# Two residual layers with per-sequence low-rank adapters and routed experts

A Trainium2 kernel in raw Bass, and a series of changes to it. Each change is traced through the code, then its result is given.

The kernel runs 64 sequences of 64 tokens in eight steps of eight sequences, with one instruction stream per engine. SP loads and gathers into the two `xraw` buffers, `b0raw` and `abraw`, and stores each step's result. ACT copies fp32 data into high parts, DVE and Pool subtract to get low parts, and PE multiplies the pairs and transposes, into eight PSUM banks in all; DVE also masks, takes the softmax sums and adds the result into `xraw`. During setup the quarters of `xraw` serve as `slots` for raw weights. In the steps, semaphores, most with targets that grow with the step number `g`, order the hand-overs between engines.

## The inputs

The reference program's inputs, by name, type and shape:

~~~text
x: float32 [64, 64, 1024]
itok_B_3_7: int32 [64]
itok_B_4_50: int32 [64]
L0_cond_A: float32 [8, 1024, 16]
L0_cond_B: float32 [8, 16, 1024]
L0_ffn_W_base: float32 [1024, 1024]
L0_ffn_b_base: float32 [1024]
L0_ffn_lora_A: float32 [16, 8, 1024]
L0_ffn_lora_B: float32 [16, 1024, 8]
L0_ffn_router_W: float32 [16, 1024]
L0_ffn_router_b: float32 [16]
L0_ffn_domain_prior: float32 [16]
L0_ffn_active: int32 [4]
L1_cond_A: float32 [64, 1024, 16]
L1_cond_B: float32 [64, 16, 1024]
L1_ffn_W: float32 [1024, 1024]
L1_ffn_b: float32 [1024]
L1_ffn_A: float32 [4, 8, 1024]
L1_ffn_Bm: float32 [4, 1024, 8]
L1_ffn_Wr: float32 [4, 1024]
~~~

## The kernel

This version passes the check below.

~~~python
from contextlib import ExitStack
import concourse.bass as bass
from concourse import mybir
F32 = mybir.dt.float32
F32R = mybir.dt.float32r
BF16 = mybir.dt.bfloat16
I32 = mybir.dt.int32
ALU = mybir.AluOpType
ACT = mybir.ActivationFunctionType
AX = mybir.AxisListType
P = 128
D = 1024
KT = D // P
SEQS = 64
LEN = 64
RANK = 16
GROUP = 8
STEPS = SEQS // GROUP
TOK = GROUP * LEN
HALF = TOK // 2
HSEQ = GROUP // 2
HR_ = HSEQ * RANK
ADAPT0 = 8
EXP = 4
ER = 8
LR = EXP * ER
FC = EXP * (ER + 1)
HC = P + LR + 2
CH = 4
KC = KT // CH
TT = TOK // P
SLOT = KT * RANK
PACK = KT * (2 * ER + 1) + 2
SLOTS = 2 * CH
SPARE = SLOTS - 1
WRING = 3
WIDE = D + FC
WIDE_PARTS = ((slice(0, 384), 0), (slice(768, WIDE), 1), (slice(384, 768), 2))
F_PART = 1
F_AT = D - 768
QUARTERS = (2, 3, 0, 1)
EPS = 1e-12
L1ROWS = (slice(0, HR_), slice(HR_, P))
L0ROWS = (slice(HR_, P), slice(0, HR_))
E0ROWS = (slice(HR_, HR_ + LR), slice(0, LR))
E1ROWS = (slice(HR_ + LR, P), slice(LR, 2 * LR))
def two_layer_adapter_lora(nc, x_in, id0_row, all_ids, a0, b0_tab, ab1_tab, w0, w1, exp0, exp0_rows,
                           exp1_in, exp1_rows, bias, identity, marks, out):
    with ExitStack() as ctx:
        def sb(name, shape, dt=F32):
            return ctx.enter_context(nc.sbuf_tensor(name, shape, dt))
        def split(name, shape):
            return sb(name + "_hi", shape, F32R), sb(name + "_lo", shape, F32R)
        def sem(name):
            return ctx.enter_context(nc.semaphore(name))
        def bank(name):
            return ctx.enter_context(nc.psum_tensor(name, [P, 512], F32))
        xraw = [sb(f"xraw{i}", [P, KT, TOK]) for i in range(2)]
        slots = [t[:, KC * i:KC * (i + 1), :].rearrange("p k t -> p (k t)") for t in xraw for i in range(CH)]
        xs = split("xs", [P, KT, HALF])
        abraw = sb("abraw", [P, GROUP, 2, SLOT])
        b0raw = sb("b0raw", [P, GROUP, SLOT])
        bst = split("bst", [P, KT, 4, HR_])
        a1s = split("a1s", [P, KT, GROUP * RANK])
        w1s = split("w1s", [P, KT, WIDE])
        m0s = split("m0s", [P, D])
        hr = sb("hr", [P, KT, 2, HC], F32R)
        m1x = split("m1x", [P, 2, D])
        k1 = split("k1", [P, TOK])
        k2 = split("k2", [P, TOK])
        c0s = split("c0s", [P, TOK])
        cm = sb("cm", [P, TOK])
        sel = sb("sel", [P, 2, P], F32R)
        hsb = sb("hsb", [P, 2, P])
        hb = hsb[:, 1, LR:LR + 1]
        hts = tuple(t[:, 0:P] for t in c0s)
        hls = split("hls", [P, 2, P])
        f0s = sb("f0s", [P, 2, FC], F32R)
        f1s = sb("f1s", [P, 2, 2, FC], F32R)
        lp = sb("lp", [P, TT * P + HR_])
        lg = sb("lg", [P, TT, EXP])
        mx = sb("mx", [P, TT])
        ex = sb("ex", [P, TT, EXP])
        rs = sb("rs", [P, 2, TT])
        ident = sb("ident", [P, P])
        mark = sb("mark", [P, HALF + P], BF16)
        mask = mark[:, 0:HALF].rearrange("p (a t) -> p a t", a=1).to_broadcast([P, 2, HALF])
        adapter_of = mark[:, HALF:]
        idi = sb("idi", [P, 2, STEPS], I32)
        idf = sb("idf", [P, 2, STEPS])
        ids = sb("ids", [1, 2 * SEQS + EXP], I32)
        cb = sb("cb", [P, 2, EXP])
        bia = sb("bia", [P, 2, KT])
        bsum = sb("bsum", [P, KT])
        hr_hi, hr_lo = hr[:, :, 0, :], hr[:, :, 1, :]
        exp1_hi, exp1_lo = (w[:, :, D:WIDE] for w in w1s)
        zs = hsb[:].rearrange("p a n -> p (a n)")[:, 0:TT * FC].rearrange("p (j e c) -> p j e c", j=TT, e=EXP)
        a0raw = m0f = rows_raw = slots[SPARE]
        w0raw = [slots[k] if k < SPARE else slots[CH - 1] for k in range(KT)]
        w1raw = [slots[CH + k % WRING] for k in range(KT)]
        exp0_raw = lp[:, 0:EXP * PACK].rearrange("p (e n) -> p e n", e=EXP)
        exp0_zl = exp0_raw[:, :, 0:KT * (ER + 1)].rearrange("p e (k c) -> p e k c", k=KT)
        exp0_cols = exp0_raw[:, :, KT * (ER + 1):PACK - 2].rearrange("p e (k r) -> p e k r", k=KT)
        exp0_routerb, exp0_prior = exp0_raw[:, :, PACK - 2], exp0_raw[:, :, PACK - 1]
        exp0s = tuple(t[:, 0:KT * FC].rearrange("p (k c) -> p k c", c=FC) for t in c0s)
        exp1_raw = cm[:, 0:KT * FC].rearrange("p (k c) -> p k c", c=FC)
        w0s = tuple(w[:, :, 0:D] for w in w1s)
        ps_p, ps_s, ps_z, ps_h, ps_t = (bank(n) for n in ("ps_p", "ps_s", "ps_z", "ps_h", "ps_t"))
        ps_d = [bank(f"ps_d{i}") for i in range(3)]
        ids_in, ident_in, marks_in, exp0_in, exp1_sem, rows_in, a0_in = (
            sem(n) for n in ("ids_in", "ident_in", "marks_in", "exp0_in", "exp1_in", "rows_in", "a0_in"))
        w0_in = [sem(f"w0_in{i}") for i in range(KT)]
        w1_in = [sem(f"w1_in{i}") for i in range(WRING)]
        x_in_sem = [sem(f"x_in{i}") for i in range(CH)]
        gathered = sem("gathered")
        stored = [sem(f"stored{i}") for i in range(CH)]
        init_done = sem("init_done")
        a0_hi, a0_lo, small_hi, small_lo, rows_hi, rows_lo = (
            sem(n) for n in ("a0_hi", "a0_lo", "small_hi", "small_lo", "rows_hi", "rows_lo"))
        w0_hi, w0_lo, w1_hi, w1_lo = (
            sem(n) for n in ("w0_hi", "w0_lo", "w1_hi", "w1_lo"))
        m0_done, m0_hi, m0_copy, m0_lo, m0t_done, m0t_hi, m0t_lo = (
            sem(n) for n in ("m0_done", "m0_hi", "m0_copy", "m0_lo", "m0t_done", "m0t_hi", "m0t_lo"))
        f0_done, f0_hi, f0_lo, bias_step, ln_done = (
            sem(n) for n in ("f0_done", "f0_hi", "f0_lo", "bias_step", "ln_done"))
        x_hi, x_lo, x_lo_dve, x_used = (sem(n) for n in ("x_hi", "x_lo", "x_lo_dve", "x_used"))
        b_hi, b_lo, a_hi, a_lo = (sem(n) for n in ("b_hi", "b_lo", "a_hi", "a_lo"))
        cm_done, c0_hi, c0_lo, sel_built, sel_done = (
            sem(n) for n in ("cm_done", "c0_hi", "c0_lo", "sel_built", "sel_done"))
        k1_hi, k1_lo, h_done, h_sum, h_copied, ht_done, ht_hi, ht_lo = (
            sem(n) for n in ("k1_hi", "k1_lo", "h_done", "h_sum", "h_copied", "ht_done", "ht_hi", "ht_lo"))
        m1_done, m1_hi, m1_lo, f1_lo = (sem(n) for n in ("m1_done", "m1_hi", "m1_lo", "f1_lo"))
        z_done, sm_step, exp_done, alpha_done, l_done, t_done, l_hi, l_lo = (
            sem(n) for n in ("z_done", "sm_step", "exp_done", "alpha_done", "l_done", "t_done", "l_hi", "l_lo"))
        z_sum, q_done, qm_done, c1_done, c1_hi, c1_lo = (
            sem(n) for n in ("z_sum", "q_done", "qm_done", "c1_done", "c1_hi", "c1_lo"))
        d_done, d_out = sem("d_done"), sem("d_out")
        block = ctx.enter_context(nc.Block())
        def steps(eng, body, apart=1):
            body(0, 0, False)
            with eng.Fori(0, (STEPS - 1 - apart) // 2) as turn:
                for u in range(2):
                    body(2 * turn + (u + 1), (u + 1) % 2, False)
            for g in range(STEPS - apart, STEPS):
                body(g, g % 2, g == STEPS - 1)
        def b_quarter(tensor, q):
            return tensor[:, :, q, :].rearrange("p k (b r) -> p b k r", b=HSEQ)
        def b_raw(q):
            seqs = slice(0, HSEQ) if q >= 2 else slice(HSEQ, GROUP)
            raw = abraw[:, seqs, 0, :] if q in (1, 2) else b0raw[:, seqs, :]
            return raw.rearrange("p b (k r) -> p b k r", k=KT)
        a_raw = abraw[:, :, 1, :].rearrange("p b (k r) -> p b k r", k=KT)
        def after_step(eng, signal, count):
            if not (isinstance(count, int) and count == 0):
                eng.wait_ge(signal, count)
        @block.sync
        def _(sp):
            def load_x(g, par, i):
                sp.dma_start(xraw[par][:, KC * i:KC * (i + 1), :],
                             x_in[bass.ds(g, 1), :, KC * i:KC * (i + 1), :]
                             .rearrange("a p k t -> p (a k) t")).then_inc(x_in_sem[i], 16)
            def pick(g):
                return [(sp.value_load(ids[0:1, bass.ds(g * GROUP + b, 1)], min_val=0, max_val=ADAPT0 - 1),
                         sp.value_load(ids[0:1, bass.ds(g * GROUP + (SEQS + b), 1)],
                                       min_val=0, max_val=SEQS - 1)) for b in range(GROUP)]
            def gather(picks, seqs):
                for b in seqs:
                    n0, n1 = picks[b]
                    sp.dma_start(b0raw[:, b, :],
                                 b0_tab[bass.ds(n0, 1)].rearrange("a p n -> p (a n)")).then_inc(gathered, 16)
                    sp.dma_start(abraw[:, b, :, :].rearrange("p a n -> p (a n)"),
                                 ab1_tab[bass.ds(n1, 1)].rearrange("a p n -> p (a n)")).then_inc(gathered, 16)
            def expert(e):
                return sp.value_load(ids[0:1, 2 * SEQS + e:2 * SEQS + e + 1], min_val=0, max_val=15)
            sp.dma_start(ids[:], all_ids).then_inc(ids_in, 16)
            sp.dma_start(a0raw, a0).then_inc(a0_in, 16)
            for k in range(SPARE):
                sp.dma_start(w0raw[k], w0[k]).then_inc(w0_in[k], 16)
            sp.wait_ge(ids_in, 16)
            experts = [expert(e) for e in range(EXP)]
            for e, n in enumerate(experts):
                sp.dma_start(exp0_raw[:, e, :], exp0[bass.ds(n, 1)].rearrange("a p n -> p (a n)")
                             ).then_inc(exp0_in, 16)
            picks = pick(0)
            sp.wait_ge(w0_lo, CH)
            sp.dma_start(w0raw[SPARE], w0[SPARE]).then_inc(w0_in[SPARE], 16)
            sp.dma_start(ident[:], identity).then_inc(ident_in, 16)
            gather(picks, range(HSEQ))
            load_x(0, 0, 0)
            gather(picks, range(HSEQ, GROUP))
            load_x(0, 0, 1)
            sp.dma_start(exp1_raw.rearrange("p k c -> p (k c)"), exp1_in).then_inc(exp1_sem, 16)
            sp.dma_start(bia[:], bias).then_inc(exp1_sem, 16)
            load_x(0, 0, 2)
            sp.wait_ge(w0_lo, KT)
            load_x(0, 0, CH - 1)
            sp.dma_start(mark[:], marks).then_inc(marks_in, 16)
            sp.dma_start(idi[:], id0_row).then_inc(marks_in, 16)
            for k in range(KT):
                if k >= WRING:
                    sp.wait_ge(w1_lo, k - WRING + 1)
                sp.dma_start(w1raw[k], w1[k]).then_inc(w1_in[k % WRING], 16)
                if k == 4:
                    sp.wait_ge(m0t_done, 1)
                    for e, n in enumerate(experts):
                        r0 = E0ROWS[0].start + e * ER
                        sp.dma_start(rows_raw[r0:r0 + ER, :],
                                     exp0_rows[bass.ds(n, 1)].rearrange("a r o -> (a r) o")
                                     ).then_inc(rows_in, 16)
                    sp.dma_start(rows_raw[E1ROWS[0], :], exp1_rows).then_inc(rows_in, 16)
            picks = pick(1)
            sp.wait_ge(b_lo, 4)
            sp.wait_ge(a_lo, 1)
            gather(picks, range(GROUP))
            for i in range(CH):
                if i == 0:
                    sp.wait_ge(w1_lo, KT)
                if i == CH - 1:
                    sp.wait_ge(rows_lo, 2)
                load_x(1, 1, i)
            def body(g, par, last):
                ahead = not (isinstance(g, int) and g >= STEPS - 2)
                if ahead:
                    picks = pick(g + 2)
                for i in range(CH):
                    sp.wait_ge(d_out, KT * g + KC * (i + 1))
                    sp.dma_start(out[bass.ds(g, 1), :, KC * i:KC * (i + 1), :]
                                 .rearrange("a p k t -> p (a k) t"),
                                 xraw[par][:, KC * i:KC * (i + 1), :]).then_inc(stored[i], 16)
                    if ahead:
                        if i == 0:
                            sp.wait_ge(a_lo, g + 2)
                        else:
                            sp.wait_ge(stored[i - 1], 16 * g + 16)
                            load_x(g + 2, par, i - 1)
                        gather(picks, range(2 * i, 2 * i + 2))
                if ahead:
                    sp.wait_ge(stored[CH - 1], 16 * g + 16)
                    load_x(g + 2, par, CH - 1)
            steps(sp, body, 3)
            for i in range(CH):
                sp.wait_ge(stored[i], 16 * STEPS)
        @block.tensor
        def _(pe):
            def product(acc, left, right, first=True, final=True):
                (lh, ll), (rh, rl) = left, right
                pe.matmul(acc, lh, rh, start=first, stop=False, skip_group_check=True)
                pe.matmul(acc, lh, rl, start=False, stop=False, skip_group_check=True)
                return pe.matmul(acc, ll, rh, start=False, stop=final, skip_group_check=True)
            def stacked(acc, high, low, right, first=True, final=True):
                n = right.shape[-1]
                pe.matmul(acc, high, right.rearrange("p a n -> p (a n)"), start=first, stop=False,
                          skip_group_check=True)
                return pe.matmul(acc[:, 0:n], low, right[:, 0, :], start=False, stop=final,
                                 skip_group_check=True)
            def part(pair, *index):
                return tuple(t[index] for t in pair)
            ALL = slice(None)
            def project(g, half):
                if half == 0:
                    pe.wait_ge(b_lo, 4 * g + 4)
                    after_step(pe, cm_done, g)
                for kc in range(CH):
                    first_step = isinstance(g, int) and g == 0
                    if half == 0 or first_step:
                        pe.wait_ge(x_lo, (CH * half if first_step else 6 * g + 2) + kc + 1)
                    elif kc % 2 == 0:
                        pe.wait_ge(x_lo, 6 * g + 6 + kc // 2 + 1)
                    else:
                        pe.wait_ge(x_lo_dve, 2 * g + (kc // 2 - 1))
                    for k in range(KC * kc, KC * (kc + 1)):
                        cols = tuple(t[:, k, 2 - 2 * half:4 - 2 * half, :].rearrange("p a n -> p (a n)")
                                     for t in bst)
                        mm = product(ps_p[:, half * HALF:(half + 1) * HALF], cols, part(xs, ALL, k, ALL),
                                     k == 0, k == KT - 1)
                    mm.then_inc(x_used, 1)
            pe.wait_ge(a0_lo, 1)
            for k in range(KT):
                pe.wait_ge(w0_lo, k + 1)
                for h in range(2):
                    mm = product(ps_d[h][:], part(a1s, ALL, k, ALL),
                                 tuple(w[:, k, h * 512:(h + 1) * 512] for w in w0s), k == 0, k == KT - 1)
            mm.then_inc(m0_done, 1)
            pe.wait_ge(small_lo, 1)
            for k in range(KT):
                mm = product(ps_z[:, 0:FC], part(a1s, ALL, k, ALL), part(exp0s, ALL, k, ALL),
                             k == 0, k == KT - 1)
            mm.then_inc(f0_done, 1)
            pe.wait_ge(m0_copy, 2)
            pe.wait_ge(ident_in, 16)
            for k in range(KT):
                to = ps_d[2] if k < KT // 2 else ps_t
                mm = pe.transpose(to[:, (k % 4) * P:(k % 4 + 1) * P], m0f[:, k * P:(k + 1) * P], ident[:])
            mm.then_inc(m0t_done, 1)
            project(0, 0)
            project(0, 1)
            pe.wait_ge(m0t_lo, 2)
            pe.wait_ge(small_lo, 4)
            pe.wait_ge(init_done, 2)
            def body(g, par, last):
                after_step(pe, h_sum, 2 * g)
                for k in range(KT):
                    high, low = (t[:, k, 1:3, :].rearrange("p a n -> p (a n)") for t in bst)
                    mm = stacked(ps_h[:, 0:2 * HC], high, low, hr[:, k, :, :],
                                 k == 0, k == KT - 1)
                mm.then_inc(h_done, 1)
                pe.wait_ge(sel_built, 2 * g + 2)
                pe.wait_ge(c0_lo, g + 1)
                after_step(pe, c1_done, g)
                for half in range(2):
                    cols = slice(half * HALF, (half + 1) * HALF)
                    pe.matmul(ps_s[:, cols], sel[:, half, :], c0s[0][:, cols], start=True, stop=False,
                              skip_group_check=True)
                    mm = pe.matmul(ps_s[:, cols], sel[:, half, :], c0s[1][:, cols], start=False, stop=True,
                                   skip_group_check=True)
                mm.then_inc(sel_done, 1)
                def wide(n):
                    cols, at = WIDE_PARTS[n]
                    for k in range(KT):
                        if isinstance(g, int) and g == 0 and n == 0:
                            pe.wait_ge(w1_lo, k + 1)
                        mm = product(ps_d[at][:, 0:cols.stop - cols.start], part(a1s, ALL, k, ALL),
                                     part(w1s, ALL, k, cols), k == 0, k == KT - 1)
                    mm.then_inc(m1_done, 1)
                def route(layer, coefs, weights):
                    for j in range(TT):
                        high, low = part(coefs, ALL, slice(j * P, (j + 1) * P))
                        mm = stacked(ps_z[:, j * 2 * FC:(j + 1) * 2 * FC], high, low,
                                     weights[:, j // 2, :, :] if layer else weights[:])
                    mm.then_inc(z_done, 1)
                def turn():
                    for j in range(TT):
                        at = j * P + (j // 2) * HR_
                        mm = pe.transpose(ps_t[:, j * P:(j + 1) * P], lp[:, at:at + P], ident[:])
                    mm.then_inc(t_done, 1)
                pe.wait_ge(a_lo, g + 1)
                after_step(pe, d_out, KT * g)
                wide(0)
                pe.wait_ge(h_copied, g + 1)
                after_step(pe, l_lo, 4 * g)
                pe.transpose(ps_t[:, 0:P], hsb[:, 0, :], ident[:])
                pe.transpose(ps_t[:, P:2 * P], hsb[:, 1, :], ident[:]).then_inc(ht_done, 1)
                pe.wait_ge(k1_lo, g + 1)
                pe.wait_ge(f0_lo, 1)
                after_step(pe, l_done, 2 * g)
                route(0, k1, f0s)
                wide(1)
                wide(2)
                pe.wait_ge(l_done, 2 * g + 1)
                pe.wait_ge(ht_lo, g + 1)
                turn()
                product(ps_s[:], part(hts, ALL, ALL), part(k1, ALL, ALL), True, False)
                pe.wait_ge(l_lo, 4 * g + 2)
                for half in range(2):
                    cols = slice(half * HALF, (half + 1) * HALF)
                    mm = product(ps_s[:, cols], part(hls, ALL, half, ALL), part(k2, ALL, cols), False, True)
                mm.then_inc(q_done, 1)
                if not last:
                    project(g + 1, 0)
                pe.wait_ge(c1_lo, 2 * g + 2)
                pe.wait_ge(f1_lo, 2 * g + 2)
                route(1, k2, f1s)
                if not last:
                    project(g + 1, 1)
                pe.wait_ge(l_done, 2 * g + 2)
                turn()
                def from_layer0(m):
                    product(ps_d[m % 3][:], part(m0s, ALL, slice(m * P, (m + 1) * P)), part(k1, ALL, ALL),
                            True, False)
                pe.wait_ge(m1_lo, 6 * g + 6)
                for m in range(3):
                    from_layer0(m)
                pe.wait_ge(l_lo, 4 * g + 4)
                for m in range(KT):
                    if m >= 3:
                        pe.wait_ge(d_out, KT * g + m - 2)
                        from_layer0(m)
                    for half in range(2):
                        cols = slice(half * HALF, (half + 1) * HALF)
                        mm = product(ps_d[m % 3][:, cols], part(m1x, ALL, half, slice(m * P, (m + 1) * P)),
                                     part(k2, ALL, cols), False, True)
                    mm.then_inc(d_done, 1)
            steps(pe, body)
        @block.scalar
        def _(act):
            def copy(dst, src):
                return act.activation(dst, src, ACT.Copy)
            def split_x(g, par, half, chunks=range(CH)):
                n = 2 * g + half
                for i in chunks:
                    act.wait_ge(x_in_sem[i], 16 * g + 16)
                    if not (isinstance(n, int) and n == 0):
                        act.wait_ge(x_used, CH * n + (i + 1 - CH))
                    copy(xs[0][:, KC * i:KC * (i + 1), :],
                         xraw[par][:, KC * i:KC * (i + 1), half * HALF:(half + 1) * HALF]).then_inc(x_hi, 1)
            def split_b(g):
                act.wait_ge(gathered, 16 * 2 * GROUP * (g + 1))
                for q in QUARTERS:
                    copy(b_quarter(bst[0], q), b_raw(q)).then_inc(b_hi, 1)
            def split_a(g):
                act.wait_ge(gathered, 16 * 2 * GROUP * (g + 1))
                copy(a1s[0][:].rearrange("p k (b r) -> p b k r", b=GROUP), a_raw).then_inc(a_hi, 1)
            def c0_high(g):
                act.wait_ge(cm_done, g + 1)
                copy(c0s[0][:], cm[:]).then_inc(c0_hi, 1)
            act.wait_ge(a0_in, 16)
            copy(a1s[0][:].rearrange("p k n -> p (k n)"), a0raw).then_inc(a0_hi, 1)
            for k in range(KT):
                act.wait_ge(w0_in[k], 16)
                copy(w0s[0][:, k, :], w0raw[k]).then_inc(w0_hi, 1)
                if k == 6:
                    act.wait_ge(exp0_in, 16 * EXP)
                    copy(exp0s[0].rearrange("p k (e c) -> p e k c", e=EXP), exp0_zl).then_inc(small_hi, 1)
                    copy(hr_hi[:, :, P:P + LR].rearrange("p k (e r) -> p e k r", e=EXP), exp0_cols
                         ).then_inc(small_hi, 1)
            act.wait_ge(bias_step, 1)
            act.activation(cb[:, 1, :], cb[:, 0, :], ACT.Ln).then_inc(ln_done, 1)
            act.activation(ex[:, 0, :], cb[:, 0, :], ACT.Exp)
            act.wait_ge(m0_done, 1)
            act.wait_ge(a0_lo, 1)
            for h in range(2):
                copy(m0f[:, h * 512:(h + 1) * 512], ps_d[h][:]).then_inc(m0_copy, 1)
                copy(m0s[0][:, h * 512:(h + 1) * 512], ps_d[h][:]).then_inc(m0_hi, 1)
            act.wait_ge(f0_done, 1)
            copy(f0s[:, 0, :], ps_z[:, 0:FC]).then_inc(f0_hi, 1)
            split_b(0)
            act.wait_ge(m0t_done, 1)
            for h, src in enumerate((ps_d[2], ps_t)):
                copy(hr_hi[:, 4 * h:4 * h + 4, 0:P], src[:].rearrange("p (k n) -> p k n", n=P)
                     ).then_inc(m0t_hi, 1)
            split_x(0, 0, 0)
            act.wait_ge(exp1_sem, 32)
            copy(exp1_hi, exp1_raw).then_inc(small_hi, 1)
            copy(hr_hi[:, :, P + LR:P + LR + 1], bia[:, 0, :].rearrange("p (k a) -> p k a", a=1)
                 ).then_inc(small_hi, 1)
            split_a(0)
            for k in range(KT):
                act.wait_ge(w1_in[k % WRING], 16 * (k // WRING + 1))
                copy(w1s[0][:, k, 0:D], w1raw[k]).then_inc(w1_hi, 1)
                if k < CH:
                    split_x(0, 0, 1, [k])
                if k == 5:
                    c0_high(0)
            act.wait_ge(rows_in, 16 * (EXP + 1))
            for half in range(2):
                copy(m1x[0][L0ROWS[half], half, :], rows_raw[L0ROWS[0], :]).then_inc(rows_hi, 1)
            def body(g, par, last):
                act.wait_ge(h_sum, 2 * g + 2)
                copy(hsb[:, 1, HR_:HR_ + LR], hsb[:, 1, 0:LR]).then_inc(h_copied, 1)
                act.wait_ge(sel_done, g + 1)
                copy(k1[0][:], ps_s[:]).then_inc(k1_hi, 1)
                def wide_high(n):
                    cols, at = WIDE_PARTS[n]
                    width = min(cols.stop, D) - cols.start
                    act.wait_ge(m1_done, 3 * g + n + 1)
                    for half in range(2):
                        if n == F_PART:
                            copy(f1s[L1ROWS[half], half, 0, :], ps_d[at][L1ROWS[half], F_AT:F_AT + FC])
                        copy(m1x[0][L1ROWS[half], half, cols.start:cols.start + width],
                             ps_d[at][L1ROWS[half], 0:width]).then_inc(m1_hi, 1)
                def coef_high(layer):
                    act.wait_ge(t_done, 2 * g + layer + 1)
                    for half in range(2):
                        rows, cols = (E0ROWS, E1ROWS)[layer][half], slice(half * HALF, (half + 1) * HALF)
                        copy(k2[0][rows, cols], ps_t[rows, cols]).then_inc(l_hi, 1)
                def softmax_exp(layer):
                    act.wait_ge(sm_step, 9 * g + 4 * layer + 3)
                    act.activation(ex[:], lg[:], ACT.Exp).then_inc(exp_done, 1)
                wide_high(0)
                act.wait_ge(ht_done, g + 1)
                copy(hts[0][:], ps_t[:, 0:P]).then_inc(ht_hi, 1)
                for half in range(2):
                    rows = E0ROWS[half]
                    copy(hls[0][rows, half, :], ps_t[rows, P:2 * P]).then_inc(ht_hi, 1)
                softmax_exp(0)
                if not last:
                    split_b(g + 1)
                    split_x(g + 1, 1 - par, 0)
                wide_high(1)
                coef_high(0)
                wide_high(2)
                act.wait_ge(c1_done, g + 1)
                for half in range(2):
                    cols = slice(half * HALF, (half + 1) * HALF)
                    copy(k2[0][L1ROWS[half], cols], cm[L1ROWS[half], cols]).then_inc(c1_hi, 1)
                if not last:
                    split_x(g + 1, 1 - par, 1)
                softmax_exp(1)
                if not last:
                    split_a(g + 1)
                coef_high(1)
                if not last:
                    c0_high(g + 1)
            steps(act, body)
        @block.vector
        def _(dve):
            def low(dst, whole, high):
                return dve.tensor_tensor(dst, whole, high.bitcast(F32), ALU.subtract)
            def masked(g):
                dve.wait_ge(x_used, 2 * CH * (g + 1))
                dve.tensor_tensor(cm[:].rearrange("p (a t) -> p a t", a=2),
                                  ps_p[:].rearrange("p (a t) -> p a t", a=2), mask, ALU.mult).then_inc(cm_done, 1)
            def select(g):
                after_step(dve, sel_done, g)
                for half in range(2):
                    dve.tensor_scalar(sel[:, half, :], adapter_of, idf[:, half, bass.ds(g, 1)], None,
                                      ALU.is_equal).then_inc(sel_built, 1)
            def c0_low(g):
                dve.wait_ge(c0_hi, g + 1)
                low(c0s[1][:], cm[:], c0s[0][:]).then_inc(c0_lo, 1)
            def split_b(g):
                for n, q in enumerate(QUARTERS):
                    dve.wait_ge(b_hi, 4 * g + n + 1)
                    low(b_quarter(bst[1], q), b_raw(q), b_quarter(bst[0], q)).then_inc(b_lo, 1)
            def split_x_odd(g, par):
                for i in (1, 3):
                    dve.wait_ge(x_hi, 2 * CH * g + CH + i + 1)
                    low(xs[1][:, KC * i:KC * (i + 1), :], xraw[par][:, KC * i:KC * (i + 1), HALF:],
                        xs[0][:, KC * i:KC * (i + 1), :]).then_inc(x_lo_dve, 1)
            for t in (*hls, f1s, *k2):
                dve.memset(t[:].bitcast(F32), 0.0)
            dve.memset(hr[:, :, :, HC - 1:HC].bitcast(F32), 0.0)
            dve.memset(hsb[:, 1, :], 0.0).then_inc(init_done, 1)
            dve.wait_ge(a0_hi, 1)
            low(a1s[1][:].rearrange("p k n -> p (k n)"), a0raw, a1s[0][:].rearrange("p k n -> p (k n)")
                ).then_inc(a0_lo, 1)
            for k in range(KT):
                dve.wait_ge(w0_hi, k + 1)
                low(w0s[1][:, k, :], w0raw[k], w0s[0][:, k, :]).then_inc(w0_lo, 1)
                if k == 6:
                    dve.wait_ge(small_hi, 2)
                    low(exp0s[1].rearrange("p k (e c) -> p e k c", e=EXP), exp0_zl,
                        exp0s[0].rearrange("p k (e c) -> p e k c", e=EXP)).then_inc(small_lo, 1)
                    low(hr_lo[:, :, P:P + LR].rearrange("p k (e r) -> p e k r", e=EXP), exp0_cols,
                        hr_hi[:, :, P:P + LR].rearrange("p k (e r) -> p e k r", e=EXP)).then_inc(small_lo, 1)
                    dve.tensor_scalar(cb[:, 0, :], exp0_prior, EPS, None, ALU.add).then_inc(bias_step, 1)
            for h in range(2):
                dve.wait_ge(m0_hi, h + 1)
                low(m0s[1][:, h * 512:(h + 1) * 512], ps_d[h][:], m0s[0][:, h * 512:(h + 1) * 512]
                    ).then_inc(m0_lo, 1)
            dve.wait_ge(f0_hi, 1)
            low(f0s[:, 1, :], ps_z[:, 0:FC], f0s[:, 0, :]).then_inc(f0_lo, 1)
            split_b(0)
            for h, src in enumerate((ps_d[2], ps_t)):
                dve.wait_ge(m0t_hi, h + 1)
                low(hr_lo[:, 4 * h:4 * h + 4, 0:P], src[:].rearrange("p (k n) -> p k n", n=P),
                    hr_hi[:, 4 * h:4 * h + 4, 0:P]).then_inc(m0t_lo, 1)
            dve.wait_ge(small_hi, 4)
            low(exp1_lo, exp1_raw, exp1_hi).then_inc(small_lo, 1)
            low(hr_lo[:, :, P + LR:P + LR + 1], bia[:, 0, :].rearrange("p (k a) -> p k a", a=1),
                hr_hi[:, :, P + LR:P + LR + 1]).then_inc(small_lo, 1)
            dve.tensor_tensor(bsum[:], bia[:, 0, :], bia[:, 1, :], ALU.add).then_inc(bias_step, 1)
            dve.wait_ge(ln_done, 1)
            dve.tensor_tensor(cb[:, 0, :], cb[:, 1, :], exp0_routerb, ALU.add).then_inc(bias_step, 1)
            dve.wait_ge(bias_step, 3)
            dve.memset(lp[:], 0.0).then_inc(init_done, 1)
            dve.wait_ge(marks_in, 32)
            dve.tensor_copy(idf[:], idi[:]).then_inc(bias_step, 1)
            for k in range(KT):
                dve.wait_ge(w1_hi, k + 1)
                low(w1s[1][:, k, 0:D], w1raw[k], w1s[0][:, k, 0:D]).then_inc(w1_lo, 1)
                if k == 5:
                    dve.wait_ge(bias_step, 4)
                    masked(0)
                    select(0)
                    c0_low(0)
            dve.wait_ge(rows_hi, 2)
            for half in range(2):
                low(m1x[1][L0ROWS[half], half, :], rows_raw[L0ROWS[0], :], m1x[0][L0ROWS[0], 0, :]
                    ).then_inc(rows_lo, 1)
            dve.wait_ge(init_done, 2)
            def body(g, par, last):
                whole = hsb[:].rearrange("p a n -> p (a n)")
                dve.wait_ge(h_done, g + 1)
                for half in range(2):
                    dve.tensor_reduce(whole[L1ROWS[half], 0:HC],
                                      ps_h[L1ROWS[1 - half], 0:2 * HC].rearrange("p (a n) -> p n a", a=2),
                                      AX.X, ALU.add).then_inc(h_sum, 1)
                dve.wait_ge(k1_hi, g + 1)
                low(k1[1][:], ps_s[:], k1[0][:]).then_inc(k1_lo, 1)
                def wide_low(n):
                    cols, at = WIDE_PARTS[n]
                    width = min(cols.stop, D) - cols.start
                    to = slice(cols.start, cols.start + width)
                    for half in range(2):
                        dve.wait_ge(m1_hi, 6 * g + 2 * n + half + 1)
                        low(m1x[1][L1ROWS[half], half, to], ps_d[at][L1ROWS[half], 0:width],
                            m1x[0][L1ROWS[half], half, to]).then_inc(m1_lo, 1)
                        if n == F_PART:
                            low(f1s[L1ROWS[half], half, 1, :], ps_d[at][L1ROWS[half], F_AT:F_AT + FC],
                                f1s[L1ROWS[half], half, 0, :]).then_inc(f1_lo, 1)
                def coef_low(layer):
                    for half in range(2):
                        rows, cols = (E0ROWS, E1ROWS)[layer][half], slice(half * HALF, (half + 1) * HALF)
                        dve.wait_ge(l_hi, 4 * g + 2 * layer + half + 1)
                        low(k2[1][rows, cols], ps_t[rows, cols], k2[0][rows, cols]).then_inc(l_lo, 1)
                def softmax(layer):
                    at = 9 * g + (4 if layer else 0)
                    dve.wait_ge(z_done, 2 * g + layer + 1)
                    dve.tensor_reduce(zs, ps_z[:, 0:TT * 2 * FC].rearrange("p (j a e c) -> p j e c a", j=TT,
                                                                           a=2, e=EXP),
                                      AX.X, ALU.add).then_inc(z_sum, 1)
                    dve.wait_ge(z_sum, 2 * g + layer + 1)
                    logits = zs[:, :, :, ER]
                    if layer == 0:
                        dve.tensor_tensor(lg[:], logits, cb[:, 0:1, :].to_broadcast([P, TT, EXP]), ALU.add
                                          ).then_inc(sm_step, 1)
                        dve.wait_ge(sm_step, at + 1)
                        logits = lg[:]
                    dve.tensor_reduce(mx[:], logits, AX.X, ALU.max).then_inc(sm_step, 1)
                    dve.wait_ge(sm_step, at + 2)
                    dve.tensor_tensor(lg[:], logits,
                                      mx[:].rearrange("p (j a) -> p j a", a=1).to_broadcast([P, TT, EXP]),
                                      ALU.subtract).then_inc(sm_step, 1)
                    dve.wait_ge(exp_done, 2 * g + layer + 1)
                    dve.tensor_reduce(rs[:, 0, :], ex[:], AX.X, ALU.add).then_inc(sm_step, 1)
                    dve.wait_ge(sm_step, at + 4)
                    dve.reciprocal(rs[:, 1, :], rs[:, 0, :]).then_inc(sm_step, 1)
                    dve.wait_ge(sm_step, at + 5)
                    dve.scalar_tensor_tensor(out=lg[:], in0=ex[:], scalar=2.0,
                                             in1=rs[:, 1, :].rearrange("p (j a) -> p j a", a=1)
                                             .to_broadcast([P, TT, EXP]),
                                             op0=ALU.mult, op1=ALU.mult).then_inc(alpha_done, 1)
                    dve.wait_ge(alpha_done, 2 * g + layer + 1)
                    to = lp[:, HR_:HR_ + TT * P].rearrange("p (j e r) -> p j e r", j=TT, r=ER)[
                        :, :, layer * EXP:(layer + 1) * EXP, :]
                    dve.tensor_tensor(to, zs[:, :, :, 0:ER],
                                      lg[:].rearrange("p j (e a) -> p j e a", a=1)
                                      .to_broadcast([P, TT, EXP, ER]), ALU.mult).then_inc(l_done, 1)
                wide_low(0)
                dve.wait_ge(ht_hi, 3 * g + 3)
                low(hts[1][:], ps_t[:, 0:P], hts[0][:])
                for half in range(2):
                    rows = E0ROWS[half]
                    ins = low(hls[1][rows, half, :], ps_t[rows, P:2 * P], hls[0][rows, half, :])
                ins.then_inc(ht_lo, 1)
                softmax(0)
                if not last:
                    split_b(g + 1)
                wide_low(1)
                coef_low(0)
                dve.wait_ge(q_done, g + 1)
                q = ps_s[:].rearrange("p (a t) -> p a t", a=2)
                dve.scalar_tensor_tensor(out=q, in0=q, scalar=hb, in1=mask,
                                         op0=ALU.add, op1=ALU.mult).then_inc(qm_done, 1)
                dve.wait_ge(qm_done, g + 1)
                dve.tensor_tensor(cm[:], cm[:], ps_s[:], ALU.add).then_inc(c1_done, 1)
                for half in range(2):
                    cols = slice(half * HALF, (half + 1) * HALF)
                    dve.wait_ge(c1_hi, 2 * g + half + 1)
                    low(k2[1][L1ROWS[half], cols], cm[L1ROWS[half], cols], k2[0][L1ROWS[half], cols]
                        ).then_inc(c1_lo, 1)
                wide_low(2)
                if not last:
                    split_x_odd(g + 1, 1 - par)
                softmax(1)
                coef_low(1)
                if not last:
                    masked(g + 1)
                for m in range(KT):
                    dve.wait_ge(d_done, KT * g + m + 1)
                    dve.scalar_tensor_tensor(out=xraw[par][:, m, :], in0=ps_d[m % 3][:],
                                             scalar=bsum[:, m:m + 1], in1=xraw[par][:, m, :],
                                             op0=ALU.add, op1=ALU.add).then_inc(d_out, 1)
                    if not last and m == 1:
                        select(g + 1)
                    if not last and m == 2:
                        c0_low(g + 1)
            steps(dve, body)
        @block.gpsimd
        def _(pool):
            def low(dst, whole, high):
                return pool.tensor_tensor(dst, whole, high.bitcast(F32), ALU.subtract)
            def split_x(g, par, half, chunks):
                for i in chunks:
                    pool.wait_ge(x_hi, 2 * CH * g + CH * half + i + 1)
                    low(xs[1][:, KC * i:KC * (i + 1), :],
                        xraw[par][:, KC * i:KC * (i + 1), half * HALF:(half + 1) * HALF],
                        xs[0][:, KC * i:KC * (i + 1), :]).then_inc(x_lo, 1)
            def split_a(g):
                pool.wait_ge(a_hi, g + 1)
                low(a1s[1][:].rearrange("p k (b r) -> p b k r", b=GROUP), a_raw,
                    a1s[0][:].rearrange("p k (b r) -> p b k r", b=GROUP)).then_inc(a_lo, 1)
            split_x(0, 0, 0, range(CH))
            split_a(0)
            split_x(0, 0, 1, range(CH))
            def body(g, par, last):
                if not last:
                    split_x(g + 1, 1 - par, 0, range(CH))
                    split_x(g + 1, 1 - par, 1, (0, 2))
                    split_a(g + 1)
            steps(pool, body)
def kernel(x, itok_B_3_7, itok_B_4_50, L0_cond_A, L0_cond_B, L0_ffn_W_base, L0_ffn_b_base, L0_ffn_lora_A,
           L0_ffn_lora_B, L0_ffn_router_W, L0_ffn_router_b, L0_ffn_domain_prior, L0_ffn_active, L1_cond_A,
           L1_cond_B, L1_ffn_W, L1_ffn_b, L1_ffn_A, L1_ffn_Bm, L1_ffn_Wr):
    import numpy as np
    import concourse.bacc as bacc
    from concourse.bass_utils import run_bass_kernel_spmd
    x, id0, id1, A0, B0, W0, b0, EA, EB, RW, Rb, prior, active, A1, B1, W1, b1, LA, LB, WR = (
        np.asarray(a) for a in (
            x, itok_B_3_7, itok_B_4_50, L0_cond_A, L0_cond_B, L0_ffn_W_base, L0_ffn_b_base, L0_ffn_lora_A,
            L0_ffn_lora_B, L0_ffn_router_W, L0_ffn_router_b, L0_ffn_domain_prior, L0_ffn_active, L1_cond_A,
            L1_cond_B, L1_ffn_W, L1_ffn_b, L1_ffn_A, L1_ffn_Bm, L1_ffn_Wr))
    def tiles(a):
        return np.swapaxes(a.reshape(*a.shape[:-1], KT, P), -1, -2)
    n_exp = EA.shape[0]
    rows = np.arange(P)
    seq_of_row, seq_of_col = rows % HR_ // RANK, np.arange(HALF) // LEN
    marks = np.concatenate([
        seq_of_row[:, None] == seq_of_col[None, :],
        np.where(rows[:, None] % RANK == rows[None, :] % RANK, rows[None, :] // RANK, -2),
    ], axis=1).astype(mybir.dt.np(BF16))
    row_ids = np.repeat(id0.reshape(STEPS, 2, HSEQ).transpose(1, 2, 0), RANK, axis=1)
    none = np.full_like(row_ids[0], -1)
    named = {
        "x_in": x.reshape(STEPS, TOK, KT, P).transpose(0, 3, 2, 1),
        "id0_row": np.stack([np.concatenate([none, row_ids[0]]), np.concatenate([row_ids[1], none])], axis=1),
        "all_ids": np.concatenate([id0, id1, active]).reshape(1, -1),
        "a0": tiles(A0.transpose(0, 2, 1)).transpose(2, 3, 0, 1).reshape(P, -1),
        "b0_tab": tiles(B0).transpose(0, 2, 3, 1).reshape(ADAPT0, P, -1),
        "ab1_tab": np.concatenate([tiles(B1).transpose(0, 2, 3, 1).reshape(SEQS, P, -1),
                                   A1.reshape(SEQS, KT, P, RANK).transpose(0, 2, 1, 3).reshape(SEQS, P, -1)],
                                  axis=2),
        "w0": W0.T.reshape(KT, P, D),
        "w1": W1.T.reshape(KT, P, D),
        "exp0": np.concatenate([
            tiles(np.concatenate([EA, RW[:, None, :]], axis=1)).transpose(0, 2, 3, 1).reshape(n_exp, P, -1),
            EB.reshape(n_exp, KT, P, ER).transpose(0, 2, 1, 3).reshape(n_exp, P, -1),
            np.repeat(np.stack([Rb, prior], axis=1)[:, None, :], P, axis=1)], axis=2),
        "exp0_rows": EB.transpose(0, 2, 1),
        "exp1_in": tiles(np.concatenate([LA, WR[:, None, :]], axis=1)).transpose(2, 3, 0, 1).reshape(P, -1),
        "exp1_rows": LB.transpose(0, 2, 1).reshape(LR, D),
        "bias": tiles(np.stack([b0, b1])).transpose(1, 0, 2),
        "identity": np.eye(P, dtype=np.float32),
        "marks": marks,
    }
    nc = bacc.Bacc("TRN2", target_bir_lowering=False, num_devices=1)
    arrays, args = {}, []
    for name, a in named.items():
        a = np.ascontiguousarray(a)
        arrays[name] = a
        args.append(nc.dram_tensor(name, a.shape, mybir.dt.from_np(a.dtype), kind="ExternalInput").ap())
    out = nc.dram_tensor("out", (STEPS, P, KT, TOK), F32, kind="ExternalOutput").ap()
    two_layer_adapter_lora(nc, *args, out)
    r = run_bass_kernel_spmd(nc, [arrays], core_ids=[0])
    y = r.results[0]["out"].reshape(STEPS, P, KT, TOK)
    return y.transpose(0, 3, 2, 1).reshape(SEQS, LEN, D)
~~~

## The check

Each version is built for the chip and then run in the instruction-level simulator with its race detector on. The run must end, and the outputs must be finite and agree with the reference within bounds. A version can fail by a data race (a PSUM bank conflict among them), a semaphore race, a deadlock, NaN or inf, wrong values, a read of memory that it has not written, or a refusal by the build. The simulator fills memory that was never written with NaN and refuses most reads of bytes that still belong to an earlier tile.

## Change 1, to the kernel above

~~~diff
--- before.py
+++ after.py
@@ -129,7 +129,8 @@
             sem(n) for n in ("cm_done", "c0_hi", "c0_lo", "sel_built", "sel_done"))
         k1_hi, k1_lo, h_done, h_sum, h_copied, ht_done, ht_hi, ht_lo = (
             sem(n) for n in ("k1_hi", "k1_lo", "h_done", "h_sum", "h_copied", "ht_done", "ht_hi", "ht_lo"))
-        m1_done, m1_hi, m1_lo, f1_lo = (sem(n) for n in ("m1_done", "m1_hi", "m1_lo", "f1_lo"))
+        m1_done, m1_hi, m1_lo, f1_hi, f1_lo = (
+            sem(n) for n in ("m1_done", "m1_hi", "m1_lo", "f1_hi", "f1_lo"))
         z_done, sm_step, exp_done, alpha_done, l_done, t_done, l_hi, l_lo = (
             sem(n) for n in ("z_done", "sm_step", "exp_done", "alpha_done", "l_done", "t_done", "l_hi", "l_lo"))
         z_sum, q_done, qm_done, c1_done, c1_hi, c1_lo = (
@@ -454,10 +455,11 @@
                     width = min(cols.stop, D) - cols.start
                     act.wait_ge(m1_done, 3 * g + n + 1)
                     for half in range(2):
-                        if n == F_PART:
-                            copy(f1s[L1ROWS[half], half, 0, :], ps_d[at][L1ROWS[half], F_AT:F_AT + FC])
                         copy(m1x[0][L1ROWS[half], half, cols.start:cols.start + width],
                              ps_d[at][L1ROWS[half], 0:width]).then_inc(m1_hi, 1)
+                        if n == F_PART:
+                            copy(f1s[L1ROWS[half], half, 0, :], ps_d[at][L1ROWS[half], F_AT:F_AT + FC]
+                                 ).then_inc(f1_hi, 1)
                 def coef_high(layer):
                     act.wait_ge(t_done, 2 * g + layer + 1)
                     for half in range(2):
@@ -587,6 +589,7 @@
                         low(m1x[1][L1ROWS[half], half, to], ps_d[at][L1ROWS[half], 0:width],
                             m1x[0][L1ROWS[half], half, to]).then_inc(m1_lo, 1)
                         if n == F_PART:
+                            dve.wait_ge(f1_hi, 2 * g + half + 1)
                             low(f1s[L1ROWS[half], half, 1, :], ps_d[at][L1ROWS[half], F_AT:F_AT + FC],
                                 f1s[L1ROWS[half], half, 0, :]).then_inc(f1_lo, 1)
                 def coef_low(layer):
~~~

The change adds a semaphore `f1_hi`, moves ACT's `f1s` copy behind the `m1x` copy in `wide_high`, and makes DVE wait on `f1_hi` before its `f1s` subtraction. Two things are to be checked: whether every `f1_hi` target of `2 * g + half + 1` matches the increments ACT makes, and whether ACT's later read of `ps_d[1]` ends before `from_layer0` overwrites that bank.

In `wide_high(1)` ACT runs the `f1s` copy once per `half`, each with `.then_inc(f1_hi, 1)`, so `f1_hi` gains two per step. DVE asks for `2 * g + half + 1`, which is 1 and 2 in step 0. The targets match.

`from_layer0(1)` writes `ps_d[1]` after `pe.wait_ge(m1_lo, 6 * g + 6)`. In step 0 the sixth `m1_lo` needs the sixth `m1_hi`, which ACT raises in `wide_high(2)`, behind both `f1s` copies in a strict FIFO queue. The bank is not overwritten early.

There remains DVE's own read of the bank. In step 0, at `half` 0, ACT's `m1x` copy raises `m1_hi` to 3, and the `f1s` copy from `ps_d[1]`, rows 0-63, comes next. At 3 DVE's `m1_hi` wait opens and its `m1x` subtraction reads `ps_d[1]`, rows 0-63. The `f1_hi` wait stands behind that subtraction, so nothing orders the two reads. The Trainium skill's page "PSUM — Partial Sum Buffer" counts two engines reading one bank and quadrant at once as a collision, even at disjoint columns.

Verdict: it fails with a data race.

Result: the version failed with a data race.

~~~text
PsumBankConflict: PSUM bank conflict (core 0): DVE READ(ps_d1) and the earlier Activation READ(ps_d1) both use PSUM bank 6, partitions 0-31, and nothing orders them: the earlier instruction is Activation instruction #64 and engine DVE is only synchronized with Activation instructions through #63. Two engines may not access one 2048-byte PSUM bank within the same 32-partition quadrant at the same time, reads included and whether or not their bytes overlap (here partitions 0-63 on Activation and 0-63 on DVE): the bank is one single-ported RAM per partition and the hardware does not arbitrate. On trn2 the NEFF runs to completion and NRT reports TRAINIUM_NC_ERROR_TYPE_PSUM_COLLISION (NRT_EXEC_COMPLETED_WITH_ERR, code 1004), a colliding read can return corrupted data and a colliding Activation or DVE write is mostly dropped; measured for every pairing of a PE write, an Activation read or write and a DVE read or write in one block, clean across quadrants and across banks. Order the two with a semaphore wait, or put them on different banks. (neuron-cc's scheduler fences such pairs, in a pass concourse does not run; Tile serializes the accesses to each PSUM bank.)
[cut]
~~~

## Change 2, to the kernel above

~~~diff
--- before.py
+++ after.py
@@ -433,7 +433,13 @@
             copy(exp1_hi, exp1_raw).then_inc(small_hi, 1)
             copy(hr_hi[:, :, P + LR:P + LR + 1], bia[:, 0, :].rearrange("p (k a) -> p k a", a=1)
                  ).then_inc(small_hi, 1)
+            act.wait_ge(f0_done, 1)
+            copy(f0s[:, 0, :], ps_z[:, 0:FC]).then_inc(f0_hi, 1)
             split_a(0)
+            act.wait_ge(bias_step, 1)
+            act.activation(cb[:, 1, :], cb[:, 0, :], ACT.Ln).then_inc(ln_done, 1)
+            act.wait_ge(ln_done, 1)
+            act.activation(ex[:, 0, :], cb[:, 1, :], ACT.Exp)
             for k in range(KT):
                 act.wait_ge(w1_in[k % WRING], 16 * (k // WRING + 1))
                 copy(w1s[0][:, k, 0:D], w1raw[k]).then_inc(w1_hi, 1)
@@ -473,6 +479,7 @@
                     rows = E0ROWS[half]
                     copy(hls[0][rows, half, :], ps_t[rows, P:2 * P]).then_inc(ht_hi, 1)
                 softmax_exp(0)
+                wide_high(1)
                 if not last:
                     split_b(g + 1)
                     split_x(g + 1, 1 - par, 0)
~~~

The change adds to ACT's stream, keeping the originals, a second `f0s` copy, a second `Ln` and `Exp` on `cb`, and another `wide_high(1)` call after `softmax_exp(0)`. Two things are to be checked: whether `cb[:, 0, :]` and `cb[:, 1, :]` are free of DVE accesses when the added `Ln` runs, and whether the `m1_hi` increments per step match the counts `wide_low` waits for.

After the first `Ln`, `ln_done` 1 lets DVE add `exp0_routerb` to `cb[:, 1, :]` and write `cb[:, 0, :]`. The added `Ln` waits only for `bias_step` 1, reached before the first `Ln`, so `cb` is not free. `wide_high` raises `m1_hi` twice per call; four calls give 8 per step against the 6 in `wide_low`. In step 0, counts 5 and 6 come from the repeated part 1, while `wide_low(2)` takes them for part 2.

Earlier in ACT's stream stands the added `copy(f0s[:, 0, :], ps_z[:, 0:FC]).then_inc(f0_hi, 1)`. `f0_done` is already 1. The original copy set `f0_hi` to 1, which frees DVE's `low(f0s[:, 1, :], ps_z[:, 0:FC], f0s[:, 0, :])`. That subtraction raises `f0_lo`, and only PE waits for `f0_lo`. ACT's waits in between reach back no further in DVE's stream than the eighth `w0_lo`, which precedes the subtraction.

Both engines therefore read `ps_z` on all 128 partitions unordered, a collision by the Trainium skill's page "PSUM — Partial Sum Buffer".

Verdict: it fails with a data race.

Result: the version failed with a data race.

~~~text
PsumBankConflict: PSUM bank conflict (core 0): Activation READ(ps_z) and the earlier DVE READ(ps_z) both use PSUM bank 2, partitions 0-31, and nothing orders them: the earlier instruction is DVE instruction #22 and engine Activation is only synchronized with DVE instructions through #19. Two engines may not access one 2048-byte PSUM bank within the same 32-partition quadrant at the same time, reads included and whether or not their bytes overlap (here partitions 0-127 on DVE and 0-127 on Activation): the bank is one single-ported RAM per partition and the hardware does not arbitrate. On trn2 the NEFF runs to completion and NRT reports TRAINIUM_NC_ERROR_TYPE_PSUM_COLLISION (NRT_EXEC_COMPLETED_WITH_ERR, code 1004), a colliding read can return corrupted data and a colliding Activation or DVE write is mostly dropped; measured for every pairing of a PE write, an Activation read or write and a DVE read or write in one block, clean across quadrants and across banks. Order the two with a semaphore wait, or put them on different banks. (neuron-cc's scheduler fences such pairs, in a pass concourse does not run; Tile serializes the accesses to each PSUM bank.)
[cut]
~~~

## Change 3, to the kernel above

This one passes the check and is taken as given; a later change starts from it.

~~~diff
--- before.py
+++ after.py
@@ -129,7 +129,8 @@
             sem(n) for n in ("cm_done", "c0_hi", "c0_lo", "sel_built", "sel_done"))
         k1_hi, k1_lo, h_done, h_sum, h_copied, ht_done, ht_hi, ht_lo = (
             sem(n) for n in ("k1_hi", "k1_lo", "h_done", "h_sum", "h_copied", "ht_done", "ht_hi", "ht_lo"))
-        m1_done, m1_hi, m1_lo, f1_lo = (sem(n) for n in ("m1_done", "m1_hi", "m1_lo", "f1_lo"))
+        m1_done, m1_hi, m1_lo, f1_hi, f1_lo = (
+            sem(n) for n in ("m1_done", "m1_hi", "m1_lo", "f1_hi", "f1_lo"))
         z_done, sm_step, exp_done, alpha_done, l_done, t_done, l_hi, l_lo = (
             sem(n) for n in ("z_done", "sm_step", "exp_done", "alpha_done", "l_done", "t_done", "l_hi", "l_lo"))
         z_sum, q_done, qm_done, c1_done, c1_hi, c1_lo = (
~~~

## Change 4, to the kernel above

~~~diff
--- before.py
+++ after.py
@@ -95,8 +95,9 @@
         hr_hi, hr_lo = hr[:, :, 0, :], hr[:, :, 1, :]
         exp1_hi, exp1_lo = (w[:, :, D:WIDE] for w in w1s)
         zs = hsb[:].rearrange("p a n -> p (a n)")[:, 0:TT * FC].rearrange("p (j e c) -> p j e c", j=TT, e=EXP)
-        a0raw = m0f = rows_raw = slots[SPARE]
-        w0raw = [slots[k] if k < SPARE else slots[CH - 1] for k in range(KT)]
+        a0raw = b0raw[:].rearrange("p b n -> p (b n)")
+        w0raw = slots
+        m0f = rows_raw = slots[SPARE]
         w1raw = [slots[CH + k % WRING] for k in range(KT)]
         exp0_raw = lp[:, 0:EXP * PACK].rearrange("p (e n) -> p e n", e=EXP)
         exp0_zl = exp0_raw[:, :, 0:KT * (ER + 1)].rearrange("p e (k c) -> p e k c", k=KT)
@@ -104,6 +105,7 @@
         exp0_routerb, exp0_prior = exp0_raw[:, :, PACK - 2], exp0_raw[:, :, PACK - 1]
         exp0s = tuple(t[:, 0:KT * FC].rearrange("p (k c) -> p k c", c=FC) for t in c0s)
         exp1_raw = cm[:, 0:KT * FC].rearrange("p (k c) -> p k c", c=FC)
+        a0s = a1s
         w0s = tuple(w[:, :, 0:D] for w in w1s)
         ps_p, ps_s, ps_z, ps_h, ps_t = (bank(n) for n in ("ps_p", "ps_s", "ps_z", "ps_h", "ps_t"))
         ps_d = [bank(f"ps_d{i}") for i in range(3)]
~~~

The change places `a0raw` in `b0raw`, gives each `w0` tile its own entry of `slots`, keeps `m0f` and `rows_raw` in `slots[SPARE]`, and adds the name `a0s`. Two things are to be checked: whether ACT and DVE have finished with `a0raw` before `gather` writes `b0raw`, and whether `w0raw[SPARE]` has been fully read before ACT writes `m0f`.

SP loads `a0` into `b0raw` and reaches `gather(picks, range(HSEQ))` after `sp.wait_ge(w0_lo, CH)`, a count of 4. ACT reads `a0raw` after `a0_in` 16 and raises `a0_hi`. DVE waits for `a0_hi` 1, subtracts from `a0raw`, and only then starts the `w0` subtractions that raise `w0_lo`. The Trainium skill's page "PSUM — Partial Sum Buffer" gives ACT and DVE strict FIFO queues, so the fourth `w0_lo` stands behind both reads. The sizes agree too: `b0raw` holds 8 * 128 = 1024 values per partition, as a slot does.

`w0raw[SPARE]` is now `slots[7]`, which `m0f` shares. ACT writes `m0f` after `act.wait_ge(m0_done, 1)`. PE raises `m0_done` after a `w0_lo` wait for each `k`, the last for 8, and that count is DVE's finished read of `w0raw[7]`. DVE's read in turn followed `w0_hi` 8, ACT's finished copy.

The other slots hold as well: `load_x` fills `slots[0]` to `slots[2]` after `w0_lo` 4 and `slots[3]` after `w0_lo` 8, and `w1raw` takes slots 4 to 6 after that same 8. `rows_raw` still follows `m0t_done`, PE's last read of `m0f`. Every reuse follows its last read.

Verdict: it passes the check.

Result: the version passed the check.

## Change 5, on top of change 3

~~~diff
--- before.py
+++ after.py
@@ -588,6 +588,7 @@
                         low(m1x[1][L1ROWS[half], half, to], ps_d[at][L1ROWS[half], 0:width],
                             m1x[0][L1ROWS[half], half, to]).then_inc(m1_lo, 1)
                         if n == F_PART:
+                            dve.wait_ge(f1_hi, 2 * g + half + 1)
                             low(f1s[L1ROWS[half], half, 1, :], ps_d[at][L1ROWS[half], F_AT:F_AT + FC],
                                 f1s[L1ROWS[half], half, 0, :]).then_inc(f1_lo, 1)
                 def coef_low(layer):
~~~

The change makes DVE wait for `f1_hi` to reach `2 * g + half + 1` before each low-part subtraction into `f1s` in `wide_low`. Two things are to be checked: whether `f1_lo` still reaches `2 * g + 2` for the PE before `route(1, k2, f1s)`, and whether an instruction that can run before each wait raises `f1_hi` to that count.

`f1_lo` is raised by the subtraction into `f1s`, once per `half`, so two per step, and PE asks for `2 * g + 2` before `route(1, k2, f1s)`. The counts agree as long as both subtractions run, and each now stands behind the new wait.

In the version it starts from, `f1_hi` is created beside `f1_lo`, and no instruction carries `.then_inc(f1_hi, 1)`. ACT's `f1s` copy raises nothing itself; the `m1x` copy after it raises `m1_hi`. The first target, in step 0 with `half` 0, is 1, and `f1_hi` stays at 0.

DVE stops there, inside `wide_low(1)`, so `coef_low(0)` never runs and `l_lo` stays at 0. PE finishes `wide(2)` and `turn()`, then stops at `pe.wait_ge(l_lo, 4 * g + 2)`, which asks for 2. ACT passes `coef_high(0)` and `wide_high(2)`, then stops at `act.wait_ge(c1_done, g + 1)`; DVE raises `c1_done` only after `coef_low(0)` and `q_done`. SP waits for `d_out`, which DVE raises later still. No stream left can raise `f1_hi`, and the kernel deadlocks.

Verdict: it deadlocks.

Result: the version deadlocked.

~~~text
DeadlockException: Deadlock detected!
simulate(): machine quiescent with 34 timeline(s) still parked — deadlock:
  core 0 I-2186: parked on DeviceAcquire { device: Engine { engine: PE, component: WAIT_STAGE }, role: OTHER, parts: DeviceParts { mask: 65535, mode: 0 } }
  core 0 I-2186: parked on SemWait { wait: SyncWait { sync_type: semaphore, id: 183, ant_name: Some("l_lo"), wait_mode: sem_ge_imm, wait_value: Some(2), wait_reg: None }, receive_overhead_ns: 29 }
  core 0 I-2187: parked on DeviceAcquire { device: Engine { engine: PE, component: WAIT_STAGE }, role: OTHER, parts: DeviceParts { mask: 65535, mode: 0 } }
  core 0 I-2188: parked on DeviceAcquire { device: Engine { engine: PE, component: WAIT_STAGE }, role: OTHER, parts: DeviceParts { mask: 65535, mode: 0 } }
[cut]
~~~

## Change 6, to the kernel above

~~~diff
--- before.py
+++ after.py
@@ -428,27 +428,40 @@
             for h, src in enumerate((ps_d[2], ps_t)):
                 copy(hr_hi[:, 4 * h:4 * h + 4, 0:P], src[:].rearrange("p (k n) -> p k n", n=P)
                      ).then_inc(m0t_hi, 1)
-            split_x(0, 0, 0)
-            act.wait_ge(exp1_sem, 32)
-            copy(exp1_hi, exp1_raw).then_inc(small_hi, 1)
-            copy(hr_hi[:, :, P + LR:P + LR + 1], bia[:, 0, :].rearrange("p (k a) -> p k a", a=1)
+            act.wait_ge(exp0_in, 16 * EXP)
+            copy(exp0s[0].rearrange("p k (e c) -> p e k c", e=EXP), exp0_zl).then_inc(small_hi, 1)
+            copy(hr_hi[:, :, P:P + LR].rearrange("p k (e r) -> p e k r", e=EXP), exp0_cols
                  ).then_inc(small_hi, 1)
-            split_a(0)
             for k in range(KT):
+                if k < CH:
+                    split_x(0, 0, 1, [k])
+                if k == 3:
+                    act.wait_ge(exp1_sem, 32)
+                    copy(exp1_hi, exp1_raw).then_inc(small_hi, 1)
+                    copy(hr_hi[:, :, P + LR:P + LR + 1], bia[:, 0, :].rearrange("p (k a) -> p k a", a=1)
+                         ).then_inc(small_hi, 1)
+                    act.wait_ge(f0_done, 1)
+                    copy(f0s[:, 0, :], ps_z[:, 0:FC]).then_inc(f0_hi, 1)
+                    split_a(0)
                 act.wait_ge(w1_in[k % WRING], 16 * (k // WRING + 1))
                 copy(w1s[0][:, k, 0:D], w1raw[k]).then_inc(w1_hi, 1)
-                if k < CH:
-                    split_x(0, 0, 1, [k])
-                if k == 5:
+                if k == 4:
                     c0_high(0)
+            act.wait_ge(bias_step, 1)
+            act.activation(cb[:, 1, :], cb[:, 0, :], ACT.Ln).then_inc(ln_done, 1)
+            act.wait_ge(ln_done, 1)
+            act.activation(ex[:, 0, :], cb[:, 1, :], ACT.Exp)
             act.wait_ge(rows_in, 16 * (EXP + 1))
             for half in range(2):
                 copy(m1x[0][L0ROWS[half], half, :], rows_raw[L0ROWS[0], :]).then_inc(rows_hi, 1)
             def body(g, par, last):
+                first = isinstance(g, int) and g == 0
                 act.wait_ge(h_sum, 2 * g + 2)
                 copy(hsb[:, 1, HR_:HR_ + LR], hsb[:, 1, 0:LR]).then_inc(h_copied, 1)
                 act.wait_ge(sel_done, g + 1)
                 copy(k1[0][:], ps_s[:]).then_inc(k1_hi, 1)
+                if not last and not first:
+                    split_b(g + 1)
                 def wide_high(n):
                     cols, at = WIDE_PARTS[n]
                     width = min(cols.stop, D) - cols.start
@@ -472,19 +485,25 @@
                 for half in range(2):
                     rows = E0ROWS[half]
                     copy(hls[0][rows, half, :], ps_t[rows, P:2 * P]).then_inc(ht_hi, 1)
+                if not last and not first:
+                    split_x(g + 1, 1 - par, 0)
                 softmax_exp(0)
-                if not last:
+                wide_high(1)
+                coef_high(0)
+                if first:
                     split_b(g + 1)
                     split_x(g + 1, 1 - par, 0)
-                wide_high(1)
-                coef_high(0)
                 wide_high(2)
-                act.wait_ge(c1_done, g + 1)
+                if not last:
+                    split_x(g + 1, 1 - par, 1, [0])
+                act.wait_ge(c1_done, 2 * g + 1)
                 for half in range(2):
                     cols = slice(half * HALF, (half + 1) * HALF)
+                    if half == 1:
+                        act.wait_ge(c1_done, 2 * g + 2)
                     copy(k2[0][L1ROWS[half], cols], cm[L1ROWS[half], cols]).then_inc(c1_hi, 1)
                 if not last:
-                    split_x(g + 1, 1 - par, 1)
+                    split_x(g + 1, 1 - par, 1, range(1, CH))
                 softmax_exp(1)
                 if not last:
                     split_a(g + 1)
~~~

The change reorders ACT's setup copies and its per-step splits, takes out the `split_x(0, 0, 0)` call, repeats some setup copies, and waits on `c1_done` separately for each half. Two things are to be checked: whether `xs` and `x_hi` still receive what `project(0, 0)` needs, and whether DVE raises `c1_done` to `2 * g + 1` and `2 * g + 2` in each step.

`split_x(0, 0, 0)` was the call that put half 0 of step 0 into `xs`. ACT's first `x_hi` must now come from `split_x(0, 0, 1, [k])` at `k` 0, which waits for `x_used` 1. That needs `project(0, 0)`, which needs `x_lo` 1, which Pool raises after `x_hi` 1: a circle.

DVE raises `c1_done` once per step, at its add into `cm`. In step 0 ACT's second half asks for 2, while DVE waits for that half's `c1_hi` before going on: a second circle.

A race comes before both. Ahead of the loop where ACT parks, the repeated `exp0s` and `hr_hi` copies raise `small_hi` from 2 to 4. DVE's `dve.wait_ge(small_hi, 4)` opens, and `low(exp1_lo, exp1_raw, exp1_hi)` reads `exp1_raw`, a view of `cm`. The one wait on that load, `act.wait_ge(exp1_sem, 32)`, now stands at `k == 3`, behind the point where ACT parks. DVE reads `cm` unordered against the DMA while engines still run; the circles show only once everything has stopped.

Verdict: it fails with a data race.

Result: the version failed with a data race.

~~~text
RaceCondition: Single-core race (core 0)
READ(cm) without proper synchronization with prior op WRITE(cm) that updates exp1_in to 16, but this READ only waited on exp1_in >= 0. The prior op is SDMA packets on HWDGE queue of SP (qSPDynamicHW) engines 0,1,2,3,4,5,6,7,8,9,10,11,12,13,14,15 (#33 on engine 0).
Prior Instruction I-347 :  SP DMACopy out=[dt.float32@cm_set:[[512, 128], [1, 288]]] in=[dt.float32@exp1_in_set:[[288, 128], [1, 288]]] queue=qSPDynamicHW mode=Copy oob_is_err=True cce_op=AluOpType.bypass single_packet=False ant_dge_precooked=True  update:S[exp1_in]+=16
[cut]
~~~
